# A change to a kernel

A Trainium2 kernel in raw Bass. Each change is traced through the code before it is run; then its result is given, and at the end why.

## The inputs

From the reference program:

~~~python
kernel_name = 'mk_adaln_d1_jaxref_r4_0fc955'
~~~

The reference program's inputs, by name, type and shape:

~~~text
L0_attn_x: float32 [2, 2048, 256]
L0_attn_ln_w: float32 [256]
L0_attn_ln_b: float32 [256]
L0_attn_f_W_in: float32 [1024, 256]
L0_attn_f_W_conv: float32 [512, 4]
L0_attn_f_b_conv: float32 [512]
L0_attn_f_W_x: float32 [48, 512]
L0_attn_f_W_dt: float32 [512, 16]
L0_attn_f_b_dt: float32 [512]
L0_attn_f_A_log: float32 [512, 16]
L0_attn_f_D: float32 [512]
L0_attn_f_W_out: float32 [256, 512]
L0_attn_b_W_in: float32 [1024, 256]
L0_attn_b_W_conv: float32 [512, 4]
L0_attn_b_b_conv: float32 [512]
L0_attn_b_W_x: float32 [48, 512]
L0_attn_b_W_dt: float32 [512, 16]
L0_attn_b_b_dt: float32 [512]
L0_attn_b_A_log: float32 [512, 16]
L0_attn_b_D: float32 [512]
L0_attn_b_W_out: float32 [256, 512]
L0_ffn_gate_w: float32 [8, 256]
L0_ffn_w1: float32 [8, 256, 256]
L0_ffn_b1: float32 [8, 256]
L0_ffn_w2: float32 [8, 256, 256]
L0_ffn_b2: float32 [8, 256]
L0_ffn_w3: float32 [8, 256, 256]
L0_ffn_b3: float32 [8, 256]
L0_ffn_sw1: float32 [512, 256]
L0_ffn_sw2: float32 [512, 256]
L0_ffn_sw3: float32 [256, 512]
L0_c: float32 [2, 256]
L0_wmod: float32 [256, 1536]
~~~

## The kernel

This version passes the check below. Parts that the changes do not touch are left out, as marked.

~~~python
from contextlib import ExitStack
import concourse.bass as bass
from concourse import mybir
ALU = mybir.AluOpType
ACT = mybir.ActivationFunctionType
AX_X = mybir.AxisListType.X
F32 = mybir.dt.float32
U32 = mybir.dt.uint32
I32 = mybir.dt.int32
P = 128
BATCH, SEQ, DM = 2, 2048, 256
DI = 2 * DM
DS = 16
DR = DM // 16
TAPS = 4
HALO = TAPS - 1
TB = 512
NBLK = BATCH * SEQ // TB
SEG = SEQ // TB
NT = TB // P
KD = DM // P
NC = DI // P
GN = 4
NG = DS // GN
CH = P // GN
UNITS = NC * GN
STEPS = 2 * NBLK
ALL_UNITS = STEPS * UNITS
RING = 7
DBU = 3
NE = 8
EPS = 1e-5
ROWS = 2 * DS
PAIRS = 2 * BATCH * SEQ
TILES = PAIRS // P + NE
T3 = NBLK * NT
UNROLL = 8
ROW = DM + 1 + BATCH
REGION = BATCH * SEQ + P
SPARE = NE * REGION
TOKENS = BATCH * SEQ
OUT_ROWS = TOKENS + 2 * NE * P
ORDER = [0, 3, 1, 2, 4, 7, 5, 6]
X_LOADS = [0, 1, 2, 2, 3, 3, 3, 3]
LAST = NBLK - 1
LATE = 4
ROUTE = 8
S_G, S_U, S_O = (3, 5), (4, 6), (7, 4)
F_CONST = 15
TAKEN = [n for n in range(NBLK) if n not in (SEG, NBLK - 1)] + [NBLK - 1, SEG]
CONV1_AT, XP2_AT, XP3_AT, CONV2_AT, CONV3_AT = (0, 1), (0, 3), (1, 0), (2, 0), (3, 3)
SILU_X_AT = (4, 3)
OUT_AT = [(4, 1), (5, 0)]
Z_AT = [(5, 2), (6, 1), (6, 3), (7, 1)]
FIRST_Z_AT = [(5, 0), (5, 2), (6, 0), (6, 1)]
SILU_Z_AT = (7, 3)
XDBL_AT = (8, 0)
FIRST_XDBL_AT = (9, 3)
FIRST_DT_AT = [(10, 0), (10, 3), (12, 0), (13, 1)]
DT_AT = [(9, 3), (10, 3), (12, 1), (13, 1)]
# ... lines 61 to 67 stand in the diff
            ("sum", 0, 1), ("x", 1, 0), ("sum", 0, 2), ("x", 1, 1), ("conv", 1, 0)]
    for q in range(STEPS):
        uses += [("conv", q + 1, 1), ("x", q + 1, 2), ("x", q + 1, 3), ("conv", q + 1, 2), ("conv", q + 1, 3)]
        uses += [("out", q - 1, 0), ("out", q - 1, 1)]
        uses += [("z", q, c) for c in range(NC)]
        if q == 0:
            uses += [("dt", 0, 3), ("sum", 0, 3)]
        uses += [("xdbl", q + 1, 0)]
        uses += [("dt", q + 1, 0), ("dt", q + 1, 1), ("sum", q + 1, 0), ("x", q + 2, 0), ("dt", q + 1, 2), ("sum", q + 1, 1)]
        uses += [("x", q + 2, 1), ("dt", q + 1, 3), ("sum", q + 1, 2), ("conv", q + 2, 0), ("sum", q + 1, 3)]
    uses += [("out", STEPS - 1, 0), ("out", STEPS - 1, 1)]
    return {use: n for n, use in enumerate(u for u in uses if 0 <= u[1] < STEPS)}
BANK_USE = bank_uses()
MOD_ORDER = [(0, 0), (1, 0), (0, 1), (0, 2), (1, 1), (1, 2)]
def mod_order(b, j):
    return MOD_ORDER.index((b, j))
def on_pool(U):
    return U % UNITS in POOL_UNITS
def vector_mults(U):
    return U + 1 - pool_mults(U)
def pool_mults(U):
    return len(POOL_UNITS) * (U // UNITS) + sum(u <= U % UNITS for u in POOL_UNITS)
def keeps_state(U):
    return U // UNITS // 2 % SEG < SEG - 1
def seeded(U):
    return U // UNITS // 2 % SEG > 0
def seeded_chunks(G):
    return sum(seeded(GN * g) for g in range(G))
def seeds(U):
    return 2 * sum(seeded(u) for u in range(U + 1))
def first_of(q):
    return 0 if q % 2 == 0 else TB - 1
def states_kept(U):
    return sum(keeps_state(u) for u in range(U + 1))
def mixer_and_experts(nc, A, out):
    with ExitStack() as top:
        sem = lambda name: top.enter_context(nc.semaphore(name))
        dram = lambda name, shape: nc.dram_tensor(name, shape, F32, kind="Internal").ap()
        xnT_dram = dram("xnT_scratch", (NBLK, P, KD * TB))
        t_dram = dram("t_scratch", (NBLK, P, NT * DM))
        bc_dram = dram("bc_scratch", (2, 2, 1, NG, GN, TB))
        dt_dram = dram("dt_scratch", (2, NC, GN, CH, TB))
        dtu_dram = dram("dtu_scratch", (2, CH, TB))
        taps_dram = dram("taps_scratch", (2 * NC, P, TAPS * P))
        slot_dram = dram("slot_scratch", (SPARE + NE * P, ROW))
        trash_dram = dram("trash_scratch", (NE * P, ROW))
        mod_dram = dram("mod_scratch", (P, BATCH * 4 * DM))
        psum = top.enter_context(nc.psum_tensor("psum", [P, 8, TB], F32))
        def pad_to(stack, address):
            if address > nc.sbuf_base:
                stack.enter_context(nc.sbuf_tensor(f"pad{address}", [P, (address - nc.sbuf_base) // 4], F32))
        keep = lambda name, shape, dt=F32: top.enter_context(nc.sbuf_tensor(name, shape, dt))
        ident = keep("ident", [P, P])
        mix = ExitStack()
        sb2 = lambda name, shape, dt=F32: mix.enter_context(nc.sbuf_tensor(name, shape, dt))
        w_x = sb2("w_x", [P, 2, NC, 48])
        w_dt = sb2("w_dt", [48, DI])
        early = nc.sbuf_base
        w_in = sb2("w_in", [P, 2, KD, 2 * DI])
        xnT = sb2("xnT", [P, 2, KD, TB])
        xp = sb2("xp", [P, 2, TB + HALO])
        taps = sb2("taps", [P, 2, TAPS, P])
        b_rep = [sb2("b_rep0", [P, NG, TB]), None]
        c_rep = [sb2("c_rep0", [P, NG, TB]), None]
        xc = sb2("xc", [P, 2, NC, TB])
        with_sums = nc.sbuf_base
        w_out = sb2("w_out", [P, 2, NC, DM])
        neg_a = sb2("neg_a", [P, 2, UNITS, NG])
        b_conv = sb2("b_conv", [P, 2, NC])
        b_dt = sb2("b_dt", [P, 2, NC])
        diag_d = sb2("diag_d", [P, 2, NC, P])
        same = sb2("same", [P, P])
        no_halo = sb2("no_halo", [P, HALO])
        ln_w = sb2("ln_w", [P, KD])
        ln_b = sb2("ln_b", [P, KD])
        halo = sb2("halo", [P, 2, NC, HALO])
        state = sb2("state", [P, 2, UNITS, NG, 1])
        sp_tmp = sb2("sp_tmp", [P, NC, TB])
        t_blk = sp_tmp[:, 0:2, :].rearrange("p a b -> p (a b)")
        x_dbl = sp_tmp[0:48, NC - 1, :]
# ... lines 148 to 188 left out
        before = sb3("before", [P, P])
# ... lines 190 to 277 left out
        same_set = sem("same_set")
# ... lines 279 to 316 left out
        dtu_done = sem("dtu_done")
        u_full = sem("u_full")
# ... lines 319 to 323 left out
        vector_mult_done = sem("vector_mult_done")
# ... lines 325 to 411 left out
        def mult_ready(eng, U):
            if on_pool(U):
                eng.wait_ge(pool_mult_done, pool_mults(U))
            else:
                eng.wait_ge(vector_mult_done, vector_mults(U))
# ... lines 417 to 419 left out
        def b_ready(eng, U):
            eng.wait_ge(b_loaded, 16 * GN * (U // UNITS + 1))
# ... lines 422 to 434 left out
        def _(sp):
# ... lines 436 to 475 left out
            def spread_rows(q):
# ... lines 477 to 484 left out
                if q >= 2:
                    last = UNITS * (q - 1) - 1
# ... lines 487 to 505 left out
                if G >= 2:
                    sp.wait_ge(exp_done, NG * GN * (G - 1))
                for a in range(GN):
                    sp.dma_start(dt_rep[a * CH:(a + 1) * CH, c % 2, :, :],
                                 dt_dram[q % 2, c].rearrange("j d t -> d j t")).then_inc(dt_loaded[c % 2], 16)
            def store_dtu(q, u):
                c, j = divmod(u, GN)
                n = pool_mults(UNITS * q + u)
                sp.wait_ge(dtu_done, NC * q + c + 1)
                if n > 2:
                    sp.wait_ge(dtu_loaded, 16 * GN * (n - 2))
                sp.dma_start(dtu_dram[n % 2], dtu[CH * j:CH * (j + 1), c, :]).then_inc(dtu_stored, 16)
            def load_dtu(q, u):
                n = pool_mults(UNITS * q + u)
                sp.wait_ge(dtu_stored, 16 * n)
                if n > 1:
                    sp.wait_ge(pool_mult_done, n - 1)
                for a in range(GN):
                    sp.dma_start(dtu_rep[a * CH:(a + 1) * CH, 0, :], dtu_dram[n % 2]).then_inc(dtu_loaded, 16)
            def spread_dtu(q, u):
                store_dtu(q, u)
                load_dtu(q, u)
            def load_sum(q):
                if q > 0:
                    sp.wait_ge(t_stored, 16 * q)
                else:
                    for n in range(NBLK):
                        sp.wait_ge(h_stored[n], 16)
                for c in range(2):
                    drained(sp, "sum", min(q + 1, STEPS - 1), c)
                sp.dma_start(t_blk, t_dram[block_of(q)]).then_inc(t_loaded, 16)
            def store_sum(q):
                for b in range(2):
                    drained(sp, "out", q, b)
                sp.dma_start(t_dram[block_of(q)], t_blk).then_inc(t_stored, 16)
            for k in range(6):
                if k == NC:
                    sp.wait_ge(late_taps_built, NC * TAPS)
                    sp.dma_start(taps_dram[NC:2 * NC].rearrange("k p n -> p k n"),
                                 taps_out[:, NC:2 * NC].rearrange("p k t m -> p k (t m)")).then_inc(taps_kept[1], 16)
                    sp.wait_ge(taps_kept[1], 16)
                load_taps(*divmod(k, NC))
            spread_rows(0)
            sp.wait_ge(mod_step, 6)
            sp.dma_start(mod_dram, mod[:, :, 2:6, :]).then_inc(mod_stored, 16)
            spread_dt(0, 0)
            store_dtu(0, POOL_UNITS[0])
            store_dt(0, 1)
            load_dtu(0, POOL_UNITS[0])
            spread(c_rep, 0, 1, c_loaded)
            def keep_tokens(n):
                sp.wait_ge(h_done, NT * (n + 1))
                sp.dma_start(t_dram[ORDER[n]], H[:, ORDER[n] * NT:(ORDER[n] + 1) * NT, :].rearrange("p t d -> p (t d)")
                             ).then_inc(h_stored[n], 16)
            for q in range(STEPS):
                if q == 0:
                    store_dt(0, 2)
                spread_dt(q, 1)
                if q == 0:
                    for n in range(1, LATE):
                        keep_tokens(n)
                    sp.dma_start(xnT_dram[ORDER[1]], xnT[:, 1].rearrange("p k t -> p (k t)")).then_inc(xnT_second, 16)
                    load_taps(1, 2)
                if q == 0:
                    load_taps(1, 3)
                    keep_turned(4)
                    for n in range(LATE, NBLK):
                        keep_tokens(n)
                    keep_turned(5)
                if q > 0:
                    store_dt(q, 3)
                    load_sum(q - 1)
                spread_dtu(q, 7)
                if q == 0:
                    keep_turned(6)
                spread_dt(q, 2)
                if q == 0:
                    keep_turned(LAST)
                if q + 2 < STEPS:
                    load_taps(q + 2, 0)
# ... lines 586 to 597 stand in the diff
                spread_dtu(q, 15)
                if q + 1 < STEPS:
                    store_dt(q + 1, 0)
                    spread_dt(q + 1, 0)
                    store_dt(q + 1, 1)
                    if q + 2 < STEPS:
                        load_taps(q + 2, 2)
                    spread_dtu(q + 1, 3)
                    store_dt(q + 1, 2)
                    if q + 2 < STEPS:
                        load_taps(q + 2, 3)
            load_sum(STEPS - 1)
            filled(sp, "z", STEPS - 1, NC - 1)
            sp.wait_ge(xp_ready, 3 * NC * STEPS)
            sp.wait_ge(prod_done, UNITS * (STEPS - 1))
            sp.wait_ge(chunk_summed, NC * (STEPS - 1))
            sp.wait_ge(mod_stored, 16)
            for dst, name in ((gate, "gate"), (fmod, None)):
                sp.dma_start(dst[:], mod_dram if name is None else A[name]).then_inc(f_gate_loaded, 16)
            def load_block(p):
                n = TAKEN[p]
                if p >= 2:
                    sp.wait_ge(f_x1, 2 * p - 2)
                sp.dma_start(x1[:, n * NT:(n + 1) * NT, :].rearrange("p t d -> p (t d)"), A["x"][n]
                             ).then_inc(f_in[p % 2], 16)
                sp.dma_start(tin[:, p % 2].rearrange("p t d -> p (t d)"), t_dram[n]).then_inc(f_in[p % 2], 16)
            load_block(0)
            load_block(1)
            for dst, name in ((sw1, "sw1"), (sw2, "sw2"), (sw3, "sw3")):
                sp.dma_start(dst[:], A[name]).then_inc(f_sw_loaded, 16)
            load_block(2)
            sp.wait_ge(trash_set, 2)
            for half, dst in enumerate((trash_dram, slot_dram[SPARE:SPARE + NE * P])):
                sp.dma_start(dst.rearrange("(a p) d -> p a d", p=P), trash[:, half * NE:(half + 1) * NE, :]
                             ).then_inc(trash_kept, 16)
            sp.dma_start(out[TOKENS:OUT_ROWS].rearrange("(a p) d -> p a d", p=P), trash[:, :, 0:DM]
                         ).then_inc(trash_kept, 16)
            load_block(3)
            store_sum(STEPS - 1)
            sp.wait_ge(t_stored, 16 * STEPS)
            for dst, name in ((w13, "w13"), (b13, "b13"), (w2, "w2")):
                src = A[name].broadcast_to((P, A[name].shape[1])) if name == "b13" else A[name]
                sp.dma_start(dst[:].rearrange("p a b -> p (a b)"), src).then_inc(f_w_loaded, 16)
            def store_block(p):
                n = TAKEN[p]
                sp.wait_ge(s_x1, 2 * p + 2)
                sp.dma_start(out[n * TB:(n + 1) * TB].rearrange("(p t) d -> p t d", t=NT), x1[:, rows_of(n), :]
                             ).then_inc(f_out, 16)
            for p in range(4, NBLK):
                load_block(p)
                store_block(p - 4)
            store_block(NBLK - 4)
            sp.wait_ge(f_x1, 2 * NBLK)
            sp.dma_start(b2.rearrange("p a b -> p (a b)"), A["b2"].broadcast_to((P, A["b2"].shape[1]))
                         ).then_inc(f_w_loaded, 16)
            store_block(NBLK - 3)
            store_block(NBLK - 2)
            def load_tile(s, r):
                row = nc.sync.value_load(first_row_u[0:1, bass.ds(s, 1)], min_val=0, max_val=SPARE + NE * P - P)
                sp.dma_start(xt[:, r % 4, :], slot_dram[bass.ds(row, P)]).then_inc(xt_loaded[r % 4], 16)
            sp.wait_ge(trash_kept, 48)
            sp.wait_ge(a_tables, 1)
            for e in range(NE):
                row = nc.sync.value_load(end_u[0:1, e:e + 1], min_val=0, max_val=SPARE - P)
                sp.dma_start(slot_dram[bass.ds(row, P)], trash_dram[e * P:(e + 1) * P]).then_inc(trash_kept, 16)
            sp.wait_ge(a_tables, 3)
            for r in range(4):
                sp.wait_ge(scattered[r], 16 * NT * 2 * NBLK // 4)
            sp.wait_ge(trash_kept, 16 * (3 + NE))
            for s in range(4):
                load_tile(s, s)
            store_block(NBLK - 1)
            def tiles(s, r):
                if not (isinstance(s, int) and s + 4 >= TILES):
                    sp.wait_ge(target_kept, s + 1)
                    sp.wait_ge(gate_done, s + 1)
                    wait_apart(sp)
                    load_tile(s + 4, r)
            tile_loop(sp, tiles)
            for r in range(4):
# ... lines 678 to 680 left out
        def _(pool):
# ... lines 682 to 743 left out
            def multiply(U):
# ... lines 745 to 748 left out
                nc.gpsimd.tensor_tensor(dbu[:, U % DBU, :, :], dtu_rep[:].broadcast_to((P, NG, TB)),
                                        b_rep[U // UNITS % 2][:], ALU.mult).then_inc(pool_mult_done, 1)
            def weigh(U):
                q = U // UNITS
                if U % UNITS == 0:
# ... lines 754 to 802 left out
            for T in range(ALL_UNITS):
                q, t = divmod(T, UNITS)
                ahead = q + 1 < STEPS
                if T + 2 < ALL_UNITS and on_pool(T + 2):
                    multiply(T + 2)
                if 0 < T < ALL_UNITS - 1:
                    weigh(T - 1)
                if t == 12 and ahead:
# ... lines 811 to 815 left out
                if t == 14 and ahead:
# ... lines 817 to 860 left out
        def _(act):
# ... lines 862 to 903 left out
                act.wait_ge(w_loaded, 16 * 5)
                nc.scalar.activation(neg_a[:], neg_a[:], ACT.Exp).then_inc(neg_a_done, 1)
                act.wait_ge(neg_a_done, 1)
                nc.scalar.activation(neg_a[:], neg_a[:], ACT.Copy, scale=-1.0).then_inc(neg_a_done, 1)
            normalise(0)
            act.wait_ge(ln_loaded, 32)
            def copy_turned(n, kd):
                act.wait_ge(xnT_full, KD * n + kd + 1)
                if n == 0:
                    bank, free = filled(act, "turn", 0, kd)
                else:
                    bank, free = turn_bank(n, kd), None
                if n >= 4 and kd == 0:
                    act.wait_ge(xnT_stored[n % 2], 16 * (n // 2 - n % 2))
                dst = xnT[:, n, kd, :] if n < 2 else xnT_out[:, n % 2, kd, :]
                nc.scalar.activation(dst, psum[:, bank, :], ACT.Identity, scale=ln_w[:, kd:kd + 1],
                                     bias=ln_b[:, kd:kd + 1]).then_inc(xnT_copied, 1)
                if n == 0:
                    act.wait_ge(xnT_copied, kd + 1)
                    act.sem_inc(free, 1)
            def keep_tokens(n):
                k = ORDER[n]
                act.wait_ge(h_done, NT * (n + 1))
                act.dma_start(t_dram[k], H[:, k * NT:(k + 1) * NT, :].rearrange("p t d -> p (t d)")
                              ).then_inc(h_stored[n], 16)
            def keep_turned(n):
                act.wait_ge(xnT_copied, KD * (n + 1))
                src = xnT[:, n] if n < 2 else xnT_out[:, n % 2]
                act.dma_start(xnT_dram[ORDER[n]], src.rearrange("p k t -> p (k t)")).then_inc(xnT_stored[n % 2], 16)
            def turn_copies(n):
                for kd in range(KD):
                    copy_turned(n, kd)
            def copy_xp(q, c):
                k = NC * q + c
                D = q % 2
                before, body, after = ((slice(0, HALO), slice(HALO, HALO + TB), slice(TB - HALO, TB)) if D == 0 else
                                       (slice(TB, TB + HALO), slice(0, TB), slice(0, HALO)))
                if k >= 2:
                    filled(act, "conv", *divmod(k - 2, NC))
                if q // 2 % SEG == 0:
                    nc.scalar.activation(xp[:, c % 2, before], no_halo[:], ACT.Copy).then_inc(xp_ready, 1)
                else:
                    act.wait_ge(xp_ready, 3 * (k - 2 * NC + 1))
                    nc.scalar.activation(xp[:, c % 2, before], halo[:, D, c, :], ACT.Copy).then_inc(xp_ready, 1)
                bank, free = filled(act, "x", q, c)
                nc.scalar.activation(xp[:, c % 2, body], psum[:, bank, :], ACT.Copy).then_inc(xp_ready, 1)
                act.wait_ge(xp_ready, 3 * k + 2)
                nc.scalar.activation(halo[:, D, c, :], xp[:, c % 2, body][:, after], ACT.Copy).then_inc(xp_ready, 1)
                act.sem_inc(free, 1)
            def copy_z(q, c):
                if c == 0 and q > 0:
                    filled(act, "out", q - 1, 1)
                if c == 0 and q == 0:
                    act.wait_ge(xnT_full, KD * (NBLK - 2))
                bank, free = filled(act, "z", q, c)
                nc.scalar.activation(sz[:, c, :], psum[:, bank, :], ACT.Copy).then_inc(free, 1)
            def copy_out(q, b):
                bank, free = filled(act, "out", q, b)
                nc.scalar.activation(t_blk[:, b * TB:(b + 1) * TB], psum[:, bank, :], ACT.Copy).then_inc(free, 1)
            def silu_z(q):
                for c in (NC - 2, NC - 1):
                    drained(act, "z", q, c)
                nc.scalar.activation(sz[:], sz[:], ACT.Silu).then_inc(sz_done, 1)
            def back_to_exp():
                nc.scalar.preload_act_table_set(EXP_AND_LN)
            def copy_conv(q, c):
                if q >= 2:
                    act.wait_ge(chunk_summed, NC * (q - 2) + c + 1)
                bank, free = filled(act, "conv", q, c)
                nc.scalar.activation(xc[:, q % 2, c, :], psum[:, bank, :], ACT.Identity,
                                     bias=b_conv[:, q % 2, c:c + 1]).then_inc(free, 1)
            def silu_xc(q):
                for c in (NC - 2, NC - 1):
                    drained(act, "conv", q, c)
                nc.scalar.activation(xc[:, q % 2], xc[:, q % 2], ACT.Silu).then_inc(xc_done, 1)
            def copy_x_dbl(q):
                if q > 0:
                    drained(act, "sum", q - 1, NC - 1)
                bank, free = filled(act, "xdbl", q, 0)
                nc.scalar.activation(x_dbl, psum[0:48, bank, :], ACT.Copy).then_inc(free, 1)
# ... lines 984 to 990 stand in the diff
                if c == NC - 1:
                    act.wait_ge(bc_stored, 16 * (q + 1))
                bank, free = filled(act, "dt", q, c)
                nc.scalar.activation(dt[:, c, :], psum[:, bank, :], ACT.Relu,
                                     bias=b_dt[:, q % 2, c:c + 1]).then_inc(sp_relu, 1)
                nc.scalar.activation(sp_tmp[:, c, :], psum[:, bank, :], ACT.Abs,
                                     bias=b_dt[:, q % 2, c:c + 1]).then_inc(free, 1)
                drained(act, "dt", q, c)
                nc.scalar.activation(sp_tmp[:, c, :], sp_tmp[:, c, :], ACT.Exp, scale=-1.0).then_inc(sp_exp, 1)
                act.wait_ge(sp_exp, k + 1)
                nc.scalar.activation(sp_tmp[:, c, :], sp_tmp[:, c, :], ACT.Ln, bias=1.0).then_inc(sp_done, 1)
            def copy_dt(q, c):
                bank, free = filled(act, "sum", q, c)
                nc.scalar.activation(dt[:, c, :], psum[:, bank, :], ACT.Copy).then_inc(free, 1)
            def save_state(U):
                q, u = divmod(U, UNITS)
                last = TB - 1 if q % 2 == 0 else 0
                act.wait_ge(scan_done, NG * (U + 1))
                nc.scalar.activation(state[:, q % 2, u, :, :], hst[:, U % RING, :, last:last + 1], ACT.Copy
                                     ).then_inc(state_saved, 1)
            def decay(U, i):
                q, u = divmod(U, UNITS)
                G, j = divmod(U, GN)
                K = NG * U + i
                if j == 0 and i == 0:
                    act.wait_ge(dt_loaded[G % 2], 16 * GN * (G // 2 + 1))
                if K >= 4:
                    act.wait_ge(scan_done, K - 3)
                kept = slice(0, TB) if i % 2 == q % 2 else (slice(1, TB) if q % 2 == 0 else slice(0, TB - 1))
                nc.scalar.activation(psum[:, PS_A + i, kept], dt_rep[:, G % 2, j, kept], ACT.Exp,
                                     scale=neg_a[:, q % 2, u, i:i + 1]).then_inc(exp_done, 1)
            def no_decay(q, pair):
                K, at = NG * UNITS * q + 2 * pair, first_of(q)
                if K >= 4:
                    act.wait_ge(scan_done, K - 2)
                nc.scalar.activation(psum[:, PS_A + 2 * pair + 1 - q % 2, at:at + 1], no_halo[:, 0:1], ACT.Copy
                                     ).then_inc(no_decay_set, 1)
            def first_decays(G):
                q, c = divmod(G, NC)
                at = first_of(q)
                act.wait_ge(dt_loaded[G % 2], 16 * GN * (G // 2 + 1))
                if seeded_chunks(G) > 0:
                    act.wait_ge(seed_done, 2 * GN * seeded_chunks(G))
                for j in range(GN):
                    nc.scalar.activation(first_decay[:, j, :], neg_a[:, q % 2, GN * c + j, :], ACT.Exp,
                                         scale=dt_rep[:, G % 2, j, at:at + 1]).then_inc(first_decay_done, 1)
            def seed(U, pair):
                q, u = divmod(U, UNITS)
                i, at = 2 * pair + 1 - q % 2, first_of(q)
                act.wait_ge(first_decay_done, GN * (seeded_chunks(U // GN) + 1))
                mult_ready(act, U)
                first = dbu[:, U % DBU, i, at:at + 1]
                nc.scalar.activation(first, first_decay[:, u % GN, i:i + 1], ACT.Identity,
                                     scale=state[:, q % 2, u, i, :], bias=first).then_inc(seed_done, 1)
            act.wait_ge(half_set, 3)
            turn_copies(0)
            for n, (j, half) in enumerate(((1, 0), (2, 1))):
                for b in range(BATCH):
                    nc.scalar.activation(mod_size[:, n, b, :], psum[:, 3 * b + j, half * DM:(half + 1) * DM], ACT.Abs
                                         ).then_inc(mod_copied, 1)
            for c in range(2):
                copy_xp(0, c)
            keep_tokens(0)
            keep_turned(0)
            late_taps()
            copy_conv(0, 0)
            normalise(1)
            copy_conv(0, 1)
            for c in range(2, NC):
                copy_xp(0, c)
            normalise(2)
            copy_conv(0, 2)
            normalise(3)
            copy_conv(0, 3)
            silu_xc(0)
            back_to_exp()
            turn_copies(1)
            copy_x_dbl(0)
            softplus(0, 0)
            normalise(4)
# ... lines 1071 to 1125 left out
            for T in range(ALL_UNITS):
                q, t = divmod(T, UNITS)
                ahead = q + 1 < STEPS
                for n in range(NG):
# ... lines 1130 to 1139 left out
                    if n == 1 and t % GN == GN - 1 and T + 1 < ALL_UNITS and seeded(T + 1):
                        first_decays((T + 1) // GN)
                    first_units(T, n)
                    if q > 0 and ahead:
# ... lines 1144 to 1160 left out
                    if (t, n) == (XDBL_AT if q > 0 else FIRST_XDBL_AT) and ahead:
# ... lines 1162 to 1170 left out
                    if ahead:
# ... lines 1172 to 1182 left out
            act.wait_ge(scan_done, NG * ALL_UNITS)
            act.wait_ge(pool_mult_done, pool_mults(ALL_UNITS - 1))
# ... lines 1185 to 1273 left out
        def _(dve):
# ... lines 1275 to 1311 left out
            def multiply(U):
                dve.wait_ge(u_full, vector_mults(U))
                b_ready(dve, U)
                dbu_free(dve, U)
                nc.vector.tensor_tensor(dbu[:, U % DBU, :, :],
                                        psum[:, PS_U:PS_U + 1, :].broadcast_to((P, NG, TB)),
                                        b_rep[U // UNITS % 2][:], ALU.mult).then_inc(vector_mult_done, 1)
            def scan(U, pair):
                q, u = divmod(U, UNITS)
# ... lines 1321 to 1453 left out
            for T in range(ALL_UNITS):
                q, t = divmod(T, UNITS)
                if T + 1 < ALL_UNITS and not on_pool(T + 1):
# ... lines 1457 to 1478 left out
            dve.wait_ge(scan_done, NG * ALL_UNITS)
            for T in range(ALL_UNITS - 2, ALL_UNITS):
# ... lines 1481 to 1583 left out
        def _(pe):
# ... lines 1585 to 1601 left out
                    elif n > LATE or (n == LATE and kd > 0):
                        pe.wait_ge(xnT_copied, KD * n + kd)
                    elif n < LATE:
                        pe.wait_ge(xnT_copied, KD * (n - 1))
                for tt in range(NT):
                    ins = nc.tensor.transpose(psum[:, bank, tt * P:(tt + 1) * P],
                                              xn[:, n % 4, tt, kd * P:(kd + 1) * P], ident[:])
                ins.then_inc(xnT_full, 1)
                if n == 0:
                    pe.wait_ge(xnT_full, kd + 1)
                    pe.sem_inc(bank_full[kd], 1)
            def turn_block(n):
                for kd in range(KD):
                    turn_xn(n, kd)
            def project_x(q, c):
                if c == 0:
                    if q < 2:
                        pe.wait_ge(xnT_copied, KD * (q + 1))
                        if q == 0:
                            pe.wait_ge(w_in_loaded, 16)
                        else:
                            pe.wait_ge(w_late, 32)
                    else:
                        pe.wait_ge(xnT_loaded[q % 2], 16 * (q // 2))
                bank, full = take_bank(pe, "x", q, c)
                for k in range(KD):
                    ins = nc.tensor.matmul(psum[:, bank, :], w_in[:, q % 2, k, c * P:(c + 1) * P],
                                           xnT[:, q % 2, k, :], start=(k == 0), stop=(k == KD - 1))
                ins.then_inc(full, 1)
            def project_z(q, c):
                bank, full = take_bank(pe, "z", q, c)
                for k in range(KD):
                    ins = nc.tensor.matmul(psum[:, bank, :], w_in[:, q % 2, k, DI + c * P:DI + (c + 1) * P],
                                           xnT[:, q % 2, k, :], start=(k == 0), stop=(k == KD - 1))
                ins.then_inc(full, 1)
            def convolve(q, c):
                k = NC * q + c
                pe.wait_ge(taps_loaded[c % 2], 16 * (k // 2 + 1))
                pe.wait_ge(xp_ready, 3 * k + 2)
                bank, full = take_bank(pe, "conv", q, c)
                for j in range(TAPS):
                    at = j if q % 2 == 0 else HALO - j
                    ins = nc.tensor.matmul(psum[:, bank, :], taps[:, c % 2, j, :], xp[:, c % 2, at:at + TB],
                                           start=(j == 0), stop=(j == TAPS - 1))
                ins.then_inc(full, 1)
            def project_out(q, b):
                if b == 0:
                    if q == 0:
                        pe.wait_ge(w_out_done, 1)
                    pe.wait_ge(t_loaded, 16 * (q + 1))
                    pe.wait_ge(yg_done, NC * (q + 1))
                bank, full = take_bank(pe, "out", q, b)
                nc.tensor.matmul(psum[:, bank, :], ident[:], t_blk[:, b * TB:(b + 1) * TB], start=True, stop=False)
                for half in range(2):
                    tok = slice((2 * b + half) * P, (2 * b + half + 1) * P)
                    for c in range(NC):
                        ins = nc.tensor.matmul(psum[:, bank, half * DM:(half + 1) * DM],
                                               sz[:, c, tok], w_out[:, q % 2, c, :],
                                               start=False, stop=(half == 1 and c == NC - 1))
                ins.then_inc(full, 1)
            def project_xdbl(q):
                pe.wait_ge(xc_done, q + 1)
                bank, full = take_bank(pe, "xdbl", q, 0)
                for c in range(NC):
                    ins = nc.tensor.matmul(psum[0:48, bank, :], w_x[:, q % 2, c, :], xc[:, q % 2, c, :],
                                           start=(c == 0), stop=(c == NC - 1))
                ins.then_inc(full, 1)
            def project_dt(q, c):
                if c == 0:
                    drained(pe, "xdbl", q, 0)
                bank, full = take_bank(pe, "dt", q, c)
                rows = slice(ROWS, ROWS + DR) if q % 2 == 0 else slice(0, DR)
                nc.tensor.matmul(psum[:, bank, :], w_dt[rows, c * P:(c + 1) * P], x_dbl[rows, :],
                                 start=True, stop=True).then_inc(full, 1)
            def sum_parts(q, c):
                pe.wait_ge(sp_relu, NC * q + c + 1)
                bank, full = take_bank(pe, "sum", q, c)
                nc.tensor.matmul(psum[:, bank, :], ident[:], dt[:, c, :], start=True, stop=False)
                pe.wait_ge(sp_done, NC * q + c + 1)
                nc.tensor.matmul(psum[:, bank, :], ident[:], sp_tmp[:, c, :], start=False, stop=True).then_inc(full, 1)
# ... lines 1682 to 1688 stand in the diff
                part = slice(CH * j, CH * (j + 1))
                nc.tensor.matmul(psum[:, PS_U, :], same[part, :], dtu[part, c, :], start=True, stop=True
                                 ).then_inc(u_full, 1)
            def sum_chunk(G):
                q, c = divmod(G, NC)
                if G > 0:
                    pe.wait_ge(yg_done, G)
                else:
                    pe.wait_ge(diag_done, 2)
                    pe.wait_ge(xnT_copied, KD * NBLK)
                nc.tensor.matmul(psum[:, PS_Y, :], diag_d[:, q % 2, c, :], xc[:, q % 2, c, :], start=True, stop=False)
                pe.wait_ge(prod_done, GN * (G + 1))
                for i in range(NG):
                    for j in range(GN):
                        ins = nc.tensor.matmul(psum[CH * j:CH * (j + 1), PS_Y, :], same[:, 0:CH],
                                               hst[:, (GN * G + j) % RING, i, :], start=False, stop=(i == NG - 1))
                ins.then_inc(chunk_summed, 1)
            turn_block(0)
            for c in range(2):
                project_x(0, c)
            for c in range(2):
                convolve(0, c)
            for c in range(2, NC):
                project_x(0, c)
            for c in range(2, NC):
                convolve(0, c)
            turn_block(1)
            pe.wait_ge(w_loaded, 16 * 5)
            project_xdbl(0)
            for c in range(2):
                project_dt(0, c)
            sum_parts(0, 0)
            for n in range(2, LATE):
                turn_block(n)
            turn_xn(4, 0)
            project_dt(0, 2)
            sum_parts(0, 1)
            pe.wait_ge(same_set, 8)
            spread_input(0)
            project_x(1, 0)
            spread_input(1)
            sum_parts(0, 2)
            project_x(1, 1)
            spread_input(2)
            convolve(1, 0)
            turn_xn(4, 1)
            for T in range(ALL_UNITS):
                q, t = divmod(T, UNITS)
                ahead = q + 1 < STEPS
                if T == 1:
                    project_x(1, 2)
                if T == 5:
                    project_z(0, 1)
                    turn_xn(LAST, 1)
                    for c in range(2, NC):
                        project_z(0, c)
                if T == 6:
                    project_dt(0, 3)
                if q > 0:
                    if t == 3:
                        project_out(q - 1, 0)
                    if t == 4:
                        project_out(q - 1, 1)
                        project_z(q, 0)
                    if t == 6:
                        project_z(q, 2)
                if ahead:
                    if t == 9:
                        project_dt(q + 1, 0)
                        project_dt(q + 1, 1)
                    if t == 11:
# ... lines 1760 to 1770 stand in the diff
                    project_xdbl(1)
                if T == 0:
                    convolve(1, 1)
                    turn_xn(5, 0)
                if T == 1:
                    turn_xn(5, 1)
                if T == 2:
                    project_x(1, 3)
                    convolve(1, 2)
                    turn_xn(6, 0)
                if T == 3:
                    convolve(1, 3)
                    turn_xn(6, 1)
                if T == 4:
                    project_z(0, 0)
                    turn_xn(LAST, 0)
                if q > 0 and ahead:
                    if t == 0:
                        convolve(q + 1, 2)
                    if t == 2:
                        convolve(q + 1, 3)
                if q > 0 and t == 5:
                    project_z(q, 1)
                if q > 0 and t == 6:
                    project_z(q, 3)
                    if ahead:
                        project_xdbl(q + 1)
                if ahead and t in range(10, 10 + NC):
                    sum_parts(q + 1, t - 10)
                if q + 2 < STEPS:
                    if t == 10:
                        project_x(q + 2, 0)
                    if t == 11:
                        project_x(q + 2, 1)
                    if t == 12:
                        convolve(q + 2, 0)
                    if t == 14:
                        convolve(q + 2, 1)
                    if t == 15:
                        project_x(q + 2, 2)
                        project_x(q + 2, 3)
            def turn(p):
                n = TAKEN[p]
                pe.wait_ge(f_h2, NT * (p + 1))
                for kd in range(KD):
                    if p > 0:
                        pe.wait_ge(t_free[kd], p)
                    for tt in range(NT):
                        ins = nc.tensor.transpose(psum[:, kd, tt * P:(tt + 1) * P],
                                                  h2[:, n * NT + tt, kd * P:(kd + 1) * P], ident[:])
                    ins.then_inc(t_full[kd], 1)
            def router(n):
                for kd in range(KD):
                    pe.wait_ge(t_free[kd], n + 1)
                if n > 0:
                    pe.wait_ge(a_taken, n)
                for tt in range(NT):
                    for kd in range(KD):
                        ins = nc.tensor.matmul(psum[:, 2, tt * NE:(tt + 1) * NE],
                                               h2T[:, n % 2, kd, tt * P:(tt + 1) * P], gate[:, kd, :],
                                               start=(kd == 0), stop=(kd == KD - 1))
                ins.then_inc(f_logits, 1)
            def count_places(p):
                pe.wait_ge(a_mask, p + 1)
                at = lambda tt: psum[:, 2, (NT + tt) * NE:(2 * NT + 1) * NE]
                nc.tensor.matmul(at(0), before[:], mask[:, p % 2, :, :].rearrange("p t e -> p (t e)"),
                                 start=True, stop=False)
                for away in range(1, NT + 1):
                    ins = nc.tensor.matmul(at(away), ones[:],
                                           mask[:, p % 2, 0:NT + 1 - away, :].rearrange("p t e -> p (t e)"),
                                           start=False, stop=(away == NT))
                ins.then_inc(a_placed, 1)
            def shared_hidden(c, j):
                for bank, w, free, full in ((S_G[c % 2], sw1, s_silu, s_g_full), (S_U[c % 2], sw2, s_u, s_u_full)):
                    if NC * j + c > 1:
                        pe.wait_ge(free, NC * j + c - 1)
                    if bank == S_O[1] and j > 0:
                        pe.wait_ge(s_o_mul, 2 * j)
                    for k in range(KD):
                        ins = nc.tensor.matmul(psum[:, bank, :], w[:, k, c * P:(c + 1) * P], h2T[:, j % 2, k, :],
# ... lines 1851 to 1865 left out
            sum_chunk(ALL_UNITS // GN - 1)
# ... lines 1867 to 1944 left out
def states_on_partitions(w):
    w = w.reshape(NC * GN, CH, NG, GN)
    return w.transpose(3, 1, 0, 2).reshape(P, UNITS, NG)
# ... lines 1948 to 1992 left out
~~~

## The check

Each version is built for the chip and then run in the instruction-level simulator with its race detector on. The run must end, and the outputs must be finite and agree with the reference within bounds. A version can fail by a data race, a semaphore race, a deadlock, NaN or inf, wrong values, a read of memory that it has not written, or a refusal by the build. The simulator fills memory that was never written with NaN and refuses most reads of bytes that still belong to an earlier tile.

## Change 1, to the kernel above

~~~diff
--- before.py
+++ after.py
@@ -61,7 +61,7 @@
 COPY_DT_AT = [(11, 1), (12, 2), (13, 3), (15, 2)]
 XP0_AT, XP1_AT, CONV0_AT = (11, 3), (12, 3), (14, 1)
 EXP_AND_LN = "natural_log_exp_and_others"
-POOL_UNITS = (3, 7, 9, 11, 15)
+POOL_UNITS = (3, 7, 10, 12, 15)
 def bank_uses():
     uses = [("turn", 0, 0), ("turn", 0, 1), ("x", 0, 0), ("x", 0, 1), ("conv", 0, 0), ("conv", 0, 1), ("x", 0, 2), ("x", 0, 3),
             ("conv", 0, 2), ("conv", 0, 3), ("xdbl", 0, 0), ("dt", 0, 0), ("dt", 0, 1), ("sum", 0, 0), ("dt", 0, 2),
@@ -586,12 +586,12 @@
                     load_taps(q + 2, 1)
                 if q > 0:
                     store_sum(q - 1)
-                spread_dtu(q, 9)
+                spread_dtu(q, 10)
                 if q + 2 < STEPS:
                     load_xnT(q + 2)
-                spread_dtu(q, 11)
                 if q == 0:
                     store_dt(0, 3)
+                spread_dtu(q, 12)
                 spread_dt(q, 3)
                 if q + 1 < STEPS:
                     spread_rows(q + 1)
@@ -984,7 +984,7 @@
             def softplus(q, c):
                 k = NC * q + c
                 if q > 0:
-                    act.wait_ge(u_full, vector_mults(UNITS * (q - 1) + GN * c + 2))
+                    act.wait_ge(u_full, vector_mults(UNITS * (q - 1) + GN * c + GN - 1))
                     act.wait_ge(dtu_stored, 16 * pool_mults(UNITS * (q - 1) + GN * c + GN - 1))
                 if c == 0 and q >= 2:
                     act.wait_ge(t_stored, 16 * (q - 1))
@@ -1682,7 +1682,7 @@
             def spread_input(U):
                 G, j = divmod(U, GN)
                 c = G % NC
-                if j == 0:
+                if j == 0 or (j == 1 and on_pool(U - 1)):
                     pe.wait_ge(dtu_done, G + 1)
                 if U > 0:
                     pe.wait_ge(vector_mult_done, vector_mults(U) - 1)
@@ -1760,11 +1760,11 @@
                         project_dt(q + 1, 2)
                     if t == 12:
                         project_dt(q + 1, 3)
-                if (t == 9 and q > 0) or (t == 13 and ahead) or T == 5:
+                if t == 8 or (t == 13 and ahead) or T == 5:
                     spread_input(T + 3)
                 if t % GN == 1 and T > GN:
                     sum_chunk(T // GN - 1)
-                if 0 < T < ALL_UNITS - 2 and not on_pool(T + 2) and T != 6 and (t != 10 or q == 0) and t != 14:
+                if 0 < T < ALL_UNITS - 2 and not on_pool(T + 2) and T != 6 and t != 9 and t != 14:
                     spread_input(T + 2)
                 if T == 8:
                     sum_parts(0, 3)
~~~

### Trace

1. The diff, hunk by hunk.
 - `POOL_UNITS` goes from (3, 7, 9, 11, 15) to (3, 7, 10, 12, 15). It feeds `on_pool`, `pool_mults`, `vector_mults`, and through them the `dtu_dram` parity, the `dbu` producer, `u_full`, `vector_mult_done` and `pool_mult_done`.
 - SP: `spread_dtu(q, 9)` and `(q, 11)` become 10 and 12. The second moves after `store_dt(0, 3)`.
 - ACT `softplus`: the `u_full` target uses `GN * c + GN - 1` instead of `+ 2`.
 - PE `spread_input`: the `dtu_done` wait also fires for j == 1 after a Pool unit.
 - PE loop: `t == 8` replaces `t == 9 and q > 0`; the exclusion becomes `t != 9`. Bank `PS_U` and `dtu` are touched.

2. Is every Vector unit spread exactly once and in order? Vector units of a step are 0, 1, 2, 4, 5, 6, 8, 9, 11, 13, 14.
 - Step 0: units 0, 1, 2 come before the loop. T=2, 3, 4 give 4, 5, 6. T=5 gives 8 by `T == 5`. T=6 is excluded. T=7 gives 9. T=8 gives 11 by `t == 8`, and its T+2=10 is on Pool. T=9 is excluded. T=10 has 12 on Pool. T=11, 12 give 13, 14. T=13 gives 16, and 15 is on Pool. T=14 is excluded, T=15 gives 17.
 - A middle step: t=0 gives 2; t=2, 3, 4 give 4, 5, 6; t=6 gives 8 because T != 6 there; t=7 gives 9; t=8 gives 11; then 13, 14, 16, 17.
 - The last step: t=13 fails `ahead`, and its T+2 is unit 15, on Pool. Nothing runs past the end.
 No unit is missed or doubled, and the order increases, so `u_full` equals `vector_mults(U)` at each spread.

3. Can `PS_U` be overwritten before its reader finishes? `pe.wait_ge(vector_mult_done, vector_mults(U) - 1)`. With U=11 in step 0, `vector_mults(11)` is 12 - 3 = 9, so PE waits for 8... units 0, 1, 2, 4, 5, 6, 8, 9 are eight products, ending with unit 9. With U=13: 14 - 4 - 1 = 9, ending with unit 11. In both cases the previous Vector product has ended. The multiply in turn waits `u_full, vector_mults(U)`. The bank has one writer and one reader in strict alternation.

4. Is `dtu` read before it is written? Chunk 2 starts with Vector unit 8 (j == 0), so 9 and 11 follow on the same PE queue after the wait. Chunk 3 starts with Pool unit 12, so no j == 0 spread happens; unit 13 has j == 1 and `on_pool(12)`, hence `dtu_done >= G + 1` = 4 in step 0. On SP, `store_dtu(q, 12)` waits `NC * q + 3 + 1`. The added clause covers exactly the unit that lost its wait.

5. Can the next step's `dtu` overwrite a chunk still being read? `softplus` supplies the waits.
 - Chunk 2: `vector_mults(11)` counts 8, 9 and 11; the old `+ 2` would have stopped at 10 and missed 11. The store wait `pool_mults(11)` is 3, covering 3, 7, 10.
 - Chunk 3: `vector_mults(15)` covers 13 and 14; `pool_mults(15)` = 5 covers 12 and 15.
 - Chunks 0 and 1: counts for 3 and 7 equal those for 2 and 6.
 The write of `dtu` itself is left out. The waits cover the same set of readers as before, chunk by chunk.

6. Do the DRAM slots and `dtu_rep` stay safe? Five Pool units per step keep n running 1, 2, 3, 4, 5, 6. Unit 10 has n=3 and stores slot 1 after `dtu_loaded >= 64`, the load of n=1. Unit 12 has n=4 and stores slot 0 after 128, the load of n=2. `load_dtu` waits `dtu_stored >= 16 * n` and `pool_mult_done >= n - 1`, so the single `dtu_rep` is not refilled before its product ends. SP issues in order 3, 7, 10, 12, 15, matching Pool's T+2 order. The DMA page of the Trainium skill says only the full 16 means landed; all targets are full multiples and each load is issued after the previous store and product.

7. Does SP's new order block itself? In step 0, `store_dt(0, 3)` now precedes unit 12. Its data and the `dtu` of chunk 3 both come from `sum_parts(0, 3)` (PE, T=8), so unit 12 could not have gone much earlier. Unit 10 needs only chunk 2 and goes first. `load_dtu(0, 12)` waits for the Pool product of unit 10, issued at Pool T=8 without any need of unit 12. `spread_dt(q, 3)` now sits behind that product; it feeds decays of units 12 to 15, later than unit 10's product, whose inputs are older units. No backward edge appears.

8. Does Pool block at T=10 in `multiply(12)`, before `weigh(9)`, in a cycle? Its load needs chunk 3's `dtu`. The earlier schedule already required that chunk at PE T=10 in step 0 and at Vector's `multiply(12)` at T=11, so Vector writes it by about T=10. Reaching there, Vector scans units up to 10 into slot 10 % 7 = 3, last used by unit 3, summed at PE T=5. Unit 11 needs slot 4, unit 4, in `sum_chunk(1)` at PE T=9, wanting products through unit 7, weighed at Pool T=8. Neither wants `weigh(9)`.

9. Does PE block at T=8? `spread_input(11)` waits for Vector's product of unit 9, issued at Vector T=8, and PE's `sum_parts(0, 3)` follows it. A cycle would need Vector or ACT to require sum (0, 3) before Vector's `multiply(9)`. The slot `dbu[9 % 3]` frees with unit 6. The old order placed `sum_parts(0, 3)` behind the product of unit 8, so the margin shrinks by one unit. The place of the copy of (0, 3) on ACT and of its `dtu` on Vector is in left-out lines; this one is not closed by print. For q > 0, t=8 precedes `project_dt(q + 1, 0)` at t=9, and unit 9 needs nothing of step q + 1. The old code waited there at t=9 for unit 10, so later steps loosen at t=9.

10. Later PE trips: T=11 `spread_input(13)` waits unit 11's product, from Vector T=10; T=12 waits unit 13's, from Vector T=12. ACT's `softplus(q + 1, 2)` at (12, 1) wants `u_full` of unit 11, given at PE t=8. `softplus(q + 1, 3)` at (13, 1) wants unit 14 from PE t=12 and the store of unit 15, which on SP follows unit 12's load, itself only behind Pool's unit 10. These are earlier than the ACT point.

11. Are `dbu` slots and engine rules kept? Unit 9 uses slot 0, 10 slot 1, 11 slot 2, 12 slot 0. `mult_ready` and `multiply` choose by `on_pool`. Pool's product reads `dtu_rep` and `b_rep`, both SBUF; Vector's reads one PSUM operand, `PS_U`, and SBUF `b_rep`. No new operand form appears, and the rule that Pool cannot touch PSUM is met. `dbu_free` is left out; it takes U and no fixed unit number shows.

12. Weighing. Counts, bank turnover, DRAM parity and reuse waits all follow the new tuple, and the chunk 3 wait and the chunk 2 target, which needed care, are adapted. The riskiest new access is PE's read of `dtu` chunk 3 by unit 13, closed by `if j == 0 or (j == 1 and on_pool(U - 1)):`. The remaining doubt is a possible hang around PE T=8 in step 0. The forecast is a pass.

Verdict before the run: it passes the check (chance of passing: 80 in 100).

### Result

The version passed the check. It also gave the right result on a Trainium2 chip.

## Why change 1 passed

A near version failed with a data race:

~~~text
RaceCondition: Single-core race (core 0)
READ(dt) without proper synchronization with prior op WRITE(dt) which is Pool instruction #78, but this READ is only synchronized with Pool instructions through #76.
Prior Instruction I-2717 :  PL TensorTensor wait:S[dt_stored1]>=32 out=[dt.float32@dt_set+1536:[[2048, 128], [1, 512]]] in=[dt.float32@dt_set+1536:[[2048, 128], [1, 512]], dt.float32@xc_set+1536:[[4096, 128], [1, 512]]] op=AluOpType.mult  update:S[dtu_done]++1
[cut]
~~~

From that version to this one:

~~~diff
--- before.py
+++ after.py
@@ -1683,5 +1683,5 @@
                 G, j = divmod(U, GN)
                 c = G % NC
-                if j == 0:
+                if j == 0 or (j == 1 and on_pool(U - 1)):
                     pe.wait_ge(dtu_done, G + 1)
                 if U > 0:
~~~

The change puts unit 12 on Pool. Unit 12 is the first of chunk 3, so PE never calls `spread_input(12)`, and its first read of chunk 3 is unit 13, with j = 1. In the kernel before the change no Pool unit had j = 0, so `if j == 0:` gave every chunk its `dtu_done` wait. Now `if j == 0 or (j == 1 and on_pool(U - 1)):` makes unit 13 wait for `G + 1`, which is 4 in step 0.

The near version has `if j == 0:` there, so PE's last such wait before unit 13 is 3, for chunk 2. Its message shows the writer: a Pool multiply, in place at `dt_set+1536`, and 1536 / 512 is chunk 3; it increments `dtu_done`. The READ is synchronized with Pool only through #76, while the write is #78. The reader is not named; it is likely the matmul of `spread_input(13)` in step 0.

The same instruction waits `dt_stored1` >= 32, likely met by `store_dt(0, 3)`. That explains why `spread_dtu(q, 12)` must stand after it on SP; the opposite order was not run. The deciding rule comes from the code and the message: a cross-engine read needs a wait that covers the write, here the wait on the writer's semaphore `dtu_done`.

The trace in hindsight. Step 4 decided it: unit 13 lost the chunk's wait and the added clause restores it, exactly what the near run shows. Step 8 is false in "Vector writes it by about T=10": the message shows a Pool TensorTensor writing the chunk and incrementing `dtu_done`. Step 9 repeats this with "its `dtu` on Vector". So the question in step 8 should have been whether Pool writes chunk 3 before its own `multiply(12)`; those lines are left out, and the run's end settles that no cycle forms there. It also settles the doubt in step 9 about PE at T=8. Step 10 is too strong in "itself only behind Pool's unit 10": `store_dtu` for unit 12 also waits on `dtu_done` for chunk 3, which Pool increments. Steps 5, 9 and 11 rested partly on left-out lines, the last on `dbu_free`.

To carry over. When work units move between engines and a wait is tied to the first unit of a chunk, check which unit now reads the chunk first on the old engine and whether that read still carries the wait on the chunk's writer.
